# Final residual phase: the first of the two expert-output additions for three of the eight token groups moved from the Vector engine to GpSimd

A Trainium2 kernel in raw Bass, reviewed for correctness before it was run.

## The reference

~~~python
import numpy as np
import jax
import jax.numpy as jnp
def _softmax(x, axis=-1):
    return jax.nn.softmax(x, axis=axis)
def _gelu(x):
    return jax.nn.gelu(x, approximate=True)
def _silu(x):
    return jax.nn.silu(x)
def _sigmoid(x):
    return jax.nn.sigmoid(x)
def _layernorm(x, axis=-1, eps=1e-05):
    m = jnp.mean(x, axis=axis, keepdims=True)
    v = jnp.var(x, axis=axis, keepdims=True)
    return (x - m) / jnp.sqrt(v + eps)
def _scatter_add(tgt, idx, src, axis=0):
    return tgt.at[idx].add(src)
def _segment_sum(src, seg, n):
    return jax.ops.segment_sum(src, seg, n)
kernel_name = 'mk_recurrent_d1_jaxref_r8_870a1b'
def setup_inputs(seed: int=0):
    np.random.seed(seed)
    _w = jnp.asarray
    def _L0_attn_setup():
        import jax, jax.numpy as jnp
        import numpy as np
        N_HEADS = 16
        key = jax.random.key(seed)
        ks = jax.random.split(key, 5)
        B, S, D = (2, 256, 128)
        dk = D // N_HEADS
        std = float(np.sqrt(2.0 / (D + D)))
        x = jax.random.normal(ks[0], (B, S, D), dtype=jnp.float32)
        w_q = jax.random.normal(ks[1], (D, D), dtype=jnp.float32) * std
        w_k = jax.random.normal(ks[2], (dk, D), dtype=jnp.float32) * std
        w_v = jax.random.normal(ks[3], (dk, D), dtype=jnp.float32) * std
        w_out = jax.random.normal(ks[4], (D, D), dtype=jnp.float32) * std
        softmax_scale = jnp.ones((1,), dtype=jnp.float32) / jnp.sqrt(jnp.float32(dk))
        return {'x': x, 'w_q': w_q, 'w_k': w_k, 'w_v': w_v, 'w_out': w_out, 'softmax_scale': softmax_scale}
    _L0_attn_in = _L0_attn_setup()
    def _L0_ffn_setup():
        import jax, jax.numpy as jnp
        import numpy as np
        B, S, D = (1, 256, 128)
        I = 256
        E = 8
        K = 2
        LIMIT = 7.0
        ALPHA = 1.702
        EPS = 1e-05
        def _swiglu(h):
            x_glu = jnp.minimum(h[..., ::2], LIMIT)
            x_lin = jnp.clip(h[..., 1::2], -LIMIT, LIMIT)
            return x_glu * jax.nn.sigmoid(ALPHA * x_glu) * (x_lin + 1.0)
        def _moe(t, gate_w, gate_b, mlp1_w, mlp1_b, mlp2_w, mlp2_b):
            T = t.shape[0]
            logits = t @ gate_w + gate_b
            top_v, top_i = jax.lax.top_k(logits, K)
            probs = jax.nn.softmax(top_v, axis=-1)
            w = jnp.zeros((T, E), t.dtype).at[jnp.arange(T)[:, None], top_i].set(probs)
            def body(acc, ew):
                w1, b1, w2, b2, we = ew
                h = _swiglu(t @ w1 + b1)
                y = h @ w2 + b2
                return (acc + we[:, None] * y, None)
            acc0 = jnp.zeros((T, t.shape[1]), t.dtype)
            acc, _ = jax.lax.scan(body, acc0, (mlp1_w, mlp1_b, mlp2_w, mlp2_b, w.T))
            return acc
        key = jax.random.key(seed)
        ks = jax.random.split(key, 4)
        s = 0.02
        return {'x': jax.random.normal(ks[0], (B, S, D), jnp.float32), 'norm_scale': jnp.ones((D,), jnp.float32), 'gate_w': jax.random.normal(ks[1], (D, E), jnp.float32) * s, 'gate_b': jnp.zeros((E,), jnp.float32), 'mlp1_w': jax.random.normal(ks[2], (E, D, 2 * I), jnp.float32) * s, 'mlp1_b': jnp.zeros((E, 2 * I), jnp.float32), 'mlp2_w': jax.random.normal(ks[3], (E, I, D), jnp.float32) * s, 'mlp2_b': jnp.zeros((E, D), jnp.float32)}
    _L0_ffn_in = _L0_ffn_setup()
    _d = {'L0_attn_x': _L0_attn_in['x'], 'L0_attn_w_q': _L0_attn_in['w_q'], 'L0_attn_w_k': _L0_attn_in['w_k'], 'L0_attn_w_v': _L0_attn_in['w_v'], 'L0_attn_w_out': _L0_attn_in['w_out'], 'L0_attn_softmax_scale': _L0_attn_in['softmax_scale'], 'L0_ffn_norm_scale': _L0_ffn_in['norm_scale'], 'L0_ffn_gate_w': _L0_ffn_in['gate_w'], 'L0_ffn_gate_b': _L0_ffn_in['gate_b'], 'L0_ffn_mlp1_w': _L0_ffn_in['mlp1_w'], 'L0_ffn_mlp1_b': _L0_ffn_in['mlp1_b'], 'L0_ffn_mlp2_w': _L0_ffn_in['mlp2_w'], 'L0_ffn_mlp2_b': _L0_ffn_in['mlp2_b']}
    _x0 = _d['L0_attn_x']
    _d['L0_attn_x'] = jax.random.normal(jax.random.fold_in(jax.random.key(seed), 1), (16, 256, 128), dtype=_x0.dtype)
    del _x0
    return _d
def reference(L0_attn_x, L0_attn_w_q, L0_attn_w_k, L0_attn_w_v, L0_attn_w_out, L0_attn_softmax_scale, L0_ffn_norm_scale, L0_ffn_gate_w, L0_ffn_gate_b, L0_ffn_mlp1_w, L0_ffn_mlp1_b, L0_ffn_mlp2_w, L0_ffn_mlp2_b):
    def _L0_attn_ref(x, w_q, w_k, w_v, w_out, softmax_scale):
        import jax, jax.numpy as jnp
        import numpy as np
        N_HEADS = 16
        B, S, D = x.shape
        dk = D // N_HEADS
        q = (x @ w_q.T).reshape(B, S, N_HEADS, dk)
        k = x @ w_k.T
        v = x @ w_v.T
        scores = jnp.einsum('bshd,btd->bhst', q, k) * softmax_scale[0]
        attn = jax.nn.softmax(scores, axis=-1)
        out = jnp.einsum('bhst,btd->bshd', attn, v).reshape(B, S, D)
        return out @ w_out.T
    def _L0_ffn_ref(x, norm_scale, gate_w, gate_b, mlp1_w, mlp1_b, mlp2_w, mlp2_b):
        import jax, jax.numpy as jnp
        import numpy as np
        B, S, D = (1, 256, 128)
        I = 256
        E = 8
        K = 2
        LIMIT = 7.0
        ALPHA = 1.702
        EPS = 1e-05
        def _swiglu(h):
            x_glu = jnp.minimum(h[..., ::2], LIMIT)
            x_lin = jnp.clip(h[..., 1::2], -LIMIT, LIMIT)
            return x_glu * jax.nn.sigmoid(ALPHA * x_glu) * (x_lin + 1.0)
        def _moe(t, gate_w, gate_b, mlp1_w, mlp1_b, mlp2_w, mlp2_b):
            T = t.shape[0]
            logits = t @ gate_w + gate_b
            top_v, top_i = jax.lax.top_k(logits, K)
            probs = jax.nn.softmax(top_v, axis=-1)
            w = jnp.zeros((T, E), t.dtype).at[jnp.arange(T)[:, None], top_i].set(probs)
            def body(acc, ew):
                w1, b1, w2, b2, we = ew
                h = _swiglu(t @ w1 + b1)
                y = h @ w2 + b2
                return (acc + we[:, None] * y, None)
            acc0 = jnp.zeros((T, t.shape[1]), t.dtype)
            acc, _ = jax.lax.scan(body, acc0, (mlp1_w, mlp1_b, mlp2_w, mlp2_b, w.T))
            return acc
        Bx, Sx, Dx = x.shape
        ms = jnp.mean(x * x, axis=-1, keepdims=True)
        t = (x * jax.lax.rsqrt(ms + EPS) * norm_scale).reshape(Bx * Sx, Dx)
        y = _moe(t, gate_w, gate_b, mlp1_w, mlp1_b, mlp2_w, mlp2_b)
        return x + y.reshape(Bx, Sx, Dx)
    x = L0_attn_x
    xn = _layernorm(x, axis=-1)
    s = _L0_attn_ref(xn, L0_attn_w_q, L0_attn_w_k, L0_attn_w_v, L0_attn_w_out, L0_attn_softmax_scale)
    g = _silu(_L0_ffn_ref(xn, L0_ffn_norm_scale, L0_ffn_gate_w, L0_ffn_gate_b, L0_ffn_mlp1_w, L0_ffn_mlp1_b, L0_ffn_mlp2_w, L0_ffn_mlp2_b))
    x = x + s * g
    return x
_drawn_inputs = setup_inputs
def setup_inputs(seed=0):
    import zlib
    import numpy as np
    out = dict(_drawn_inputs(seed))
    spreads = {'L0_ffn_norm_scale': (1.0, 0.6),
     'L0_ffn_gate_b': (0.0, 0.8),
     'L0_ffn_mlp1_b': (0.0, 0.8),
     'L0_ffn_mlp2_b': (0.0, 0.8)}
    factors = {'L0_ffn_gate_w': 8.0, 'L0_ffn_mlp1_w': 8.0, 'L0_ffn_mlp2_w': 8.0}
    for name, (base, spread) in spreads.items():
        noise = np.random.default_rng([zlib.crc32(name.encode()), seed]).standard_normal(out[name].shape)
        drawn = base * np.exp(spread * noise) if base else spread * noise
        out[name] = jnp.asarray(drawn.astype(out[name].dtype))
    for name, factor in factors.items():
        out[name] = (out[name] * factor).astype(out[name].dtype)
    return out
~~~

## The kernel before

This version passed the check below.

Parts that the change does not touch are left out, as marked.

~~~python
from contextlib import ExitStack
import numpy as np
import concourse.bass as bass
from concourse import mybir
from concourse.alu_op_type import AluOpType as ALU
ACT = mybir.ActivationFunctionType
F32 = mybir.dt.float32
BF16 = mybir.dt.bfloat16
I32 = mybir.dt.int32
AX = mybir.AxisListType.X
P = 128
B, S, D = 16, 256, 128
HEADS = 16
DK = D // HEADS
TOKENS = B * S
TILES = TOKENS // P
GROUPS = TILES // 4
E, INNER, TOPK = 8, 256, 2
LIMIT, ALPHA, EPS = 7.0, 1.702, 1e-5
UNITS = 2 * B
HU = HEADS // 2
UCOLS = HU * S
CH = 8
KROWS = 9 * DK
MROW = 96
SORTED = TOPK * TOKENS // P + E
PAIRS = SORTED // 2
ROW = D + 4
BIG = 3.0e38
def replicated(ap, times, at):
    dims = [list(d) for d in ap.ap]
    return bass.AP(ap.tensor, ap.offset, dims[:at] + [[0, times]] + dims[at:])
def await_ge(eng, semaphore, value, passed):
    eng.wait_ge(semaphore, value)
    if not isinstance(value, int):
        eng.sem_inc(passed, 1)
def build(nc, x, wq, w24, wout, nscale, gate_b, w1, b1, w2, b2, scale, out):
    ctx = ExitStack()
    with ctx:
        def sb(name, shape, dt=F32):
            return ctx.enter_context(nc.sbuf_tensor(name, shape, dt))
        def sem(name):
            return ctx.enter_context(nc.semaphore(name))
        q_dram = nc.dram_tensor("q_dram", [B, 3, P, S], BF16, kind="Internal").ap()
        bias_dram = nc.dram_tensor("bias_dram", [3, E * 2 * INNER + E * D], BF16, kind="Internal").ap()
        sorted_dram = nc.dram_tensor("sorted_dram", [SORTED * P, ROW], F32, kind="Internal").ap()
        y_dram = nc.dram_tensor("y_dram", [TOPK * TOKENS + SORTED * P, D], F32, kind="Internal").ap()
        x_all = sb("x_all", [P, TILES, D])
        xn_all = sb("xn_all", [P, TILES, D])
        s_all = sb("s_all", [P, TILES, D])
        w1_sb = sb("w1_sb", [P, E * 2 * INNER])
# ... lines 52 to 106 left out
        eid_s = sb("eid_s", [P, 2, 10])
        eid_i = sb("eid_i", [1, 2, 10], I32)
        pf = probs[:, :, :, :].rearrange("p a b c -> p (a b c)")
        rt = s_all[:, 8:TILES, :].rearrange("p (i t) d -> p i (t d)", t=2)
        scan = w1_sb[:, 0:768].rearrange("p (i c) -> p i c", i=2)
        cmp_n = w1_sb[:, 768:1024].rearrange("p (e t) -> p e t", e=E)
        cmp_t = w1_sb[:, 1024:1600].rearrange("p (t e) -> p t e", e=E)
        cmp_s = w1_sb[:, 1600:1672]
        k_rest = pf[:, 4672:5184].rearrange("p (i t d) -> p i t d", i=2, d=DK)
        k_rows = pf[:, 5184:7232].bitcast(BF16).rearrange("p (t c) -> p t c", c=P)
        t_raw = sb("t_raw", [P, 2, D])
        r_col = sb("r_col", [P, 2, 1])
        pos_st = sb("pos_st", [P, 2, TOPK], I32)
        row_st = sb("row_st", [P, 2, TOPK, ROW])
        xs = sb("xs", [P, 4, 2, ROW])
        xT = pf[:, 0:512].rearrange("p (a c) -> p a c", a=2)
        glu = pf[:, 512:1536].rearrange("p (a c) -> p a c", a=2)
        lin = pf[:, 1536:2560].rearrange("p (a c) -> p a c", a=2)
        th = pf[:, 2560:3584].rearrange("p (a c) -> p a c", a=2)
        gt = pf[:, 3584:4608].rearrange("p (a c) -> p a c", a=2)
        hid = pf[:, 4608:5632].rearrange("p (a c) -> p a c", a=2)
        hT = pf[:, 5632:6144]
        ys = pf[:, 6144:7168].rearrange("p (a t c) -> p a t c", a=4, t=2)
        pad_at = sb("pad_at", [P, 4, 2])
        p_st = sb("p_st", [P, 4, 2])
        dest_i = sb("dest_i", [P, 4, 2], I32)
        yb = q_all[:, :].rearrange("p (a t c) -> p a t c", a=4, t=4)
        fb = qs[:, :, :].rearrange("p i c -> p (i c)").bitcast(F32).rearrange("p (a t d) -> p a t d", a=8, t=4)
        ps = ctx.enter_context(nc.psum_tensor("ps", [P, 8, 512], F32))
        ex_bank = [ps[:, 0, :], ps[:, 1, :], ps[:, 5, :]]
        mx_bank = [ps[:, 2, :], ps[:, 3, :], ps[:, 6, :]]
        BANKS = ((0, 1, 2, 0, 1, 2, 0, 1), (2, 0, 1, 2, 0, 1, 2, 1))
        pv_bank = ps[:, 4, :]
        key_bank = [ps[:, 6, :], ps[:, 7, :], pv_bank, ex_bank[2]]
        onT_ps, s_ps = ps[:, 7, 0:S], ps[:, 7, 0:2 * D]
        mT_ps = ps[:, 7, S:S + S // 2].bitcast(BF16)[0:3 * HU, :]
        names = """x_in0 x_in1 x_in2 x_in3 wp_in w_in w2_in w1_in w24_ok pad_in ident_ok krow_in const_in stat var_ok std_ok ms_ok rms_ok xn_ok xT_ps xT_sb q_ps q_sb kv_ps kv_sb
            krow_ok kst_ps kst_sb v_ok bias_ok bias_w bias_r dve ones_in
            qpart q_w0 q_w1 qs_in0 qs_in1 qs_in2 qs_in3 km_in0 km_in1 ke_in0 ke_in1 v_in0 v_in1
            max_ps max_ok mpart mT_ps mT_sb m_in0 m_in1 exp_ps exp_ok pv_ok oT_sb oT_ps inv_ok on_ok onT_ps onT_sb
            s_ps s_ok oh_ok rank_ps rank_sb e_ok e_exp route_ok prow pool_row scat0 scat1
            xs_in0 xs_in1 xs_in2 xs_in3 xsT_ps xsT_sb h_ps g_ok l_ok th_ok gt_ok hid_ok hT_ps hT_sb y_ps y_ok dest_ok p_ok y_out0 y_out1 y_out2 y_out3
            yb_in0 yb_in1 yb_in2 yb_in3 f_ok fth_ok fy_ok silu_ok so_ok o_ok out_done pool_passed sp_passed pe_passed""".split()
        m = {n: sem(n) for n in names}
        q_w = [m["q_w0"], m["q_w1"]]
        qs_in = [m[f"qs_in{i}"] for i in range(4)]
        km_in, ke_in, v_in = ([m[f"{n}_in{i}"] for i in range(2)] for n in ("km", "ke", "v"))
        m_in = [m["m_in0"], m["m_in1"]]
        xs_in = [m[f"xs_in{i}"] for i in range(4)]
        yb_in = [m[f"yb_in{i}"] for i in range(4)]
        scat = [m["scat0"], m["scat1"]]
        y_out = [m[f"y_out{i}"] for i in range(4)]
        x_in = [m[f"x_in{i}"] for i in range(4)]
        N_WP, N_W = 4, 5
        TURN_O_AT, PROJECT_AT, TURN_M_AT, TURN_ON_AT, VALUES_AT = 1, 1, 4, 7, (6, 7)
        EVAC_S_AT, EVAC_M_AT, EVAC_ON_AT = 2, 3, 7
        HALF_AT = 2
        NORM_AT = 2
        QT = TILES // 4
        def f_of(g):
            return fb[:, g % 4, :, :]
        def attention(eng, step):
            for u in range(-2, 4):
                step(u, u)
            with eng.Fori(1, UNITS // 4 - 1) as it:
                for r in range(4):
                    step(4 * it + r, 4 + r)
            for u in range(UNITS - 4, UNITS):
                step(u, u)
        def last_and_first(attend, expert):
            for i in range(3):
                attend(UNITS + i, UNITS + i)
                expert(i - 1, i - 1)
        def experts(eng, step):
            for q in range(2, 8):
                step(q, q)
            with eng.Fori(2, PAIRS // 4 - 1) as it:
                for r in range(4):
                    step(4 * it + r, 8 + r)
            for q in range(PAIRS - 4, PAIRS + 2):
                step(q, q)
        block = ctx.enter_context(nc.Block())
        @block.sync
        def _(sp):
            xv = x.rearrange("(t p) d -> p t d", p=P)
            for h in range(4):
                sp.dma_start(x_all[:, QT * h:QT * h + QT, :], xv[:, QT * h:QT * h + QT, :]).then_inc(x_in[h], 16)
            for dst, src in (
                (bias_in[:, 0:32], b1.rearrange("(p c) -> p c", p=P)),
                (bias_in[:, 32:40], b2.rearrange("(p c) -> p c", p=P)),
                (ns_row[:, :], nscale.rearrange("(a d) -> a d", a=1).to_broadcast([P, D])),
                (gb_row[:, :], gate_b.rearrange("(a d) -> a d", a=1).to_broadcast([P, E])),
                (wout_sb[:, :], wout),
            ):
                sp.dma_start(dst, src).then_inc(m["w_in"], 16)
            def load_q(u, n, g, gn):
                await_ge(sp, q_w[gn % 2], 32 * (g // 2) + 32, m["sp_passed"])
                if n >= 4:
                    await_ge(sp, m["exp_ps"], CH * (u - 3), m["sp_passed"])
                src = q_dram[bass.ds(2 * g + (n % 4) // 2, 1)].rearrange("a i (d h) s -> (a i d) (h s)", d=DK)
                src = src[:, (n % 2) * UCOLS:(n % 2 + 1) * UCOLS]
                sp.dma_start(qs[0:KROWS, n % 4, :], replicated(src, 3, 0)).then_inc(qs_in[n % 4], 16)
            def load_k(dst, b, s):
                sp.dma_start(dst, k_stack[:, bass.ds(b * S, S)]).then_inc(s, 16)
            def load_v(b, n):
                sp.dma_start(v_use[:, n % 2, :, :], v_all[:, bass.ds(2 * b, 2), :]).then_inc(v_in[n % 2], 16)
            await_ge(sp, m["ones_in"], 1, m["sp_passed"])
            for u in range(3):
                load_q(u, u, 0, 0)
            await_ge(sp, m["kst_sb"], 1, m["sp_passed"])
            await_ge(sp, m["v_ok"], 1, m["sp_passed"])
            load_k(k_max[:, 0, :], 0, km_in[0])
            load_k(k_max[:, 1, :], 1, km_in[1])
# ... lines 220 to 235 left out
            def turn(u, n):
                if n >= 0:
                    loads(u, n)
                if -1 <= n <= UNITS - 2:
                    await_ge(sp, m["mT_sb"], u + 2, m["sp_passed"])
                    sp.dma_start(qs[MROW:MROW + 3, (n + 1) % 4, :], m_T[:, (n + 1) % 2, :]
                                 ).then_inc(m_in[(n + 1) % 2], 16)
            def loads(u, n):
                if n + 3 < UNITS:
                    load_q(u + 3, n + 3, (u - n % 4) // 4 + (n % 4 + 3) // 4, n // 4 + (n % 4 + 3) // 4)
                if n % 2 == 0 and n // 2 + 2 < B:
                    await_ge(sp, m["max_ps"], CH * (u + 2), m["sp_passed"])
                    if n < 4:
                        sp.wait_ge(m["kst_sb"], 4)
                    load_k(k_max[:, (n // 2) % 2, :], (u - n % 2) // 2 + 2, km_in[(n // 2) % 2])
                if n % 2 == 0 and n // 2 + 1 < B:
                    if n >= 2:
                        await_ge(sp, m["exp_ps"], CH * u, m["sp_passed"])
                    load_k(k_exp[:, (n // 2 + 1) % 2, :], (u - n % 2) // 2 + 1, ke_in[(n // 2 + 1) % 2])
                if n % 2 == 1 and n // 2 + 1 < B:
                    if n >= 3:
                        await_ge(sp, m["pv_ok"], u - 1, m["sp_passed"])
                    else:
                        sp.wait_ge(m["v_ok"], 2)
# ... lines 260 to 277 left out
            for u in range(24, UNITS):
                turn(u, u)
            await_ge(sp, scat[0], 8 * TOPK * TILES, m["sp_passed"])
            await_ge(sp, scat[1], 8 * TOPK * TILES, m["sp_passed"])
            def load_sorted(q, n):
                if n >= 4:
                    await_ge(sp, m["xsT_ps"], q - 3, m["sp_passed"])
                    await_ge(sp, m["p_ok"], q - 3, m["sp_passed"])
                    await_ge(sp, m["dest_ok"], 3 * (q - 3), m["sp_passed"])
                sp.dma_start(xs[:, n % 4, :, :],
                             sorted_dram[bass.ds(q * 2 * P, 2 * P), :].rearrange("(t p) c -> p t c", p=P)
# ... lines 289 to 294 left out
            for r in range(4):
                await_ge(sp, y_out[r], 4 * SORTED, m["sp_passed"])
            yv = y_dram[0:TOPK * TOKENS, :].rearrange("(t p k) d -> p t (k d)", p=P, k=TOPK)
            ov = out.rearrange("(t p) d -> p t d", p=P)
            for g in range(4):
                sp.dma_start(yb[:, g, :, :], yv[:, 4 * g:4 * g + 4, :]).then_inc(yb_in[g], 16)
            for g in range(GROUPS):
                if g + 4 < GROUPS:
                    sp.wait_ge(m["f_ok"], g + 1)
                    sp.dma_start(yb[:, g, :, :], yv[:, 4 * g + 16:4 * g + 20, :]).then_inc(yb_in[g], 16)
                sp.wait_ge(m["o_ok"], g + 1)
                sp.dma_start(ov[:, 4 * g:4 * g + 4, :], x_all[:, 4 * g:4 * g + 4, :]).then_inc(m["out_done"], 16)
            await_ge(sp, m["out_done"], 16 * GROUPS, m["sp_passed"])
        @block.gpsimd
        def _(pool):
            gp = nc.gpsimd
            count = [0]
            def link(ins):
                count[0] += 1
                ins.then_inc(m["prow"], 1)
                await_ge(pool, m["prow"], count[0], m["pool_passed"])
            link(gp.memset(ones_f[:, :], 1.0))
            link(gp.affine_select(out=ident[:, :], in_=ones_f[:, :], compare_op=ALU.is_equal, fill=0.0, base=0,
# ... lines 318 to 343 left out
            def split_q(g, n):
                r = n % 2
                qv = q_all[:, bass.ds(g * 512, 512)]
                await_ge(pool, m["q_sb"], g + 1, m["pool_passed"])
                if n >= 2:
                    await_ge(pool, q_w[r], 32 * ((g - r) // 2), m["pool_passed"])
                gp.tensor_copy(q_parts[:, r, 0, :], qv).then_inc(m["qpart"], 1)
                await_ge(pool, m["qpart"], 4 * g + 1, m["pool_passed"])
                gp.tensor_tensor(q_rest[:, r, :], qv, q_parts[:, r, 0, :], ALU.subtract).then_inc(m["qpart"], 1)
                await_ge(pool, m["qpart"], 4 * g + 2, m["pool_passed"])
                gp.tensor_copy(q_parts[:, r, 1, :], q_rest[:, r, :]).then_inc(m["qpart"], 1)
                await_ge(pool, m["qpart"], 4 * g + 3, m["pool_passed"])
                gp.tensor_tensor(q_parts[:, r, 2, :], q_rest[:, r, :], q_parts[:, r, 1, :],
                                 ALU.subtract).then_inc(m["qpart"], 1)
                await_ge(pool, m["qpart"], 4 * g + 4, m["pool_passed"])
                for b in range(2):
                    gp.dma_start(q_dram[bass.ds(2 * g + b, 1)].rearrange("a i p s -> p (a i) s"),
                                 q_parts[:, r, :, b * S:(b + 1) * S]).then_inc(q_w[r], 16)
            PER = 6
            def scatter(t, n):
                r = n % 2
                done = PER * t
                if n >= 2:
                    await_ge(pool, scat[r], 32 * ((t - r) // 2), m["pool_passed"])
                gp.tensor_copy(r_col[:, r, :], lnb[:, 1, bass.ds(t, 1)]).then_inc(m["pool_row"], 1)
                gp.tensor_tensor(t_raw[:, r, :], xn_all[:, bass.ds(t, 1), :].rearrange("p a d -> p (a d)"),
                                 ns_row[:, :], ALU.mult).then_inc(m["pool_row"], 1)
                gp.tensor_copy(pos_st[:, r, :], pos_i[:, bass.ds(t, 1), :].rearrange("p a k -> p (a k)")
                               ).then_inc(m["pool_row"], 1)
                gp.tensor_copy(row_st[:, r, :, D:D + 2], meta[:, bass.ds(t, 1), :, :].rearrange("p a k c -> p (a k) c")
                               ).then_inc(m["pool_row"], 1)
                await_ge(pool, m["pool_row"], done + 4, m["pool_passed"])
                for k in range(TOPK):
                    gp.tensor_scalar(row_st[:, r, k, 0:D], t_raw[:, r, :], r_col[:, r, :], 1.0,
                                     ALU.mult, ALU.mult).then_inc(m["pool_row"], 1)
                await_ge(pool, m["pool_row"], done + PER, m["pool_passed"])
                for k in range(TOPK):
                    gp.indirect_dma_start(out=sorted_dram, out_offset=bass.IndirectOffsetOnAxis(ap=pos_st[:, r, k:k + 1], axis=0),
                                          in_=row_st[:, r, k, :], in_offset=None).then_inc(scat[r], 16)
            split_q(0, 0)
            split_q(1, 1)
            with pool.Fori(1, GROUPS // 2) as it:
                for h in range(2):
                    split_q(2 * it + h, 2 + h)
            await_ge(pool, m["route_ok"], 1, m["pool_passed"])
            await_ge(pool, m["pad_in"], 64, m["pool_passed"])
            await_ge(pool, m["w_in"], 16 * N_W, m["pool_passed"])
            for t in range(4):
                scatter(t, t)
            with pool.Fori(1, GROUPS - 1) as it:
                for r in range(4):
                    scatter(4 * it + r, 4 + r)
            for t in range(TILES - 4, TILES):
                scatter(t, t)
            def prepare(q, n):
                r = n % 4
                await_ge(pool, xs_in[r], 16 * ((q - r) // 4) + 16, m["pool_passed"])
                if n >= 4:
                    await_ge(pool, y_out[r], 32 * ((q - r) // 4), m["pool_passed"])
                gp.tensor_tensor(pad_at[:, r, :], xs[:, r, :, D + 2], tile_no[:, bass.ds(2 * q, 2)], ALU.mult
                                 ).then_inc(m["dest_ok"], 1)
                await_ge(pool, m["dest_ok"], 3 * q + 1, m["pool_passed"])
                gp.tensor_tensor(pad_at[:, r, :], xs[:, r, :, D], pad_at[:, r, :], ALU.add).then_inc(m["dest_ok"], 1)
                await_ge(pool, m["dest_ok"], 3 * q + 2, m["pool_passed"])
                if n >= 4:
                    await_ge(pool, m["y_ok"], 2 * (q - 3), m["pool_passed"])
                gp.tensor_copy(p_st[:, r, :], xs[:, r, :, D + 1]).then_inc(m["p_ok"], 1)
                gp.tensor_copy(dest_i[:, r, :], pad_at[:, r, :]).then_inc(m["dest_ok"], 1)
                await_ge(pool, m["dest_ok"], 3 * q + 3, m["pool_passed"])
            def send(q, n):
                r = n % 4
                await_ge(pool, m["y_ok"], 2 * q + 2, m["pool_passed"])
                for t in range(2):
                    gp.indirect_dma_start(out=y_dram, out_offset=bass.IndirectOffsetOnAxis(ap=dest_i[:, r, t:t + 1], axis=0),
                                          in_=ys[:, r, t, :], in_offset=None).then_inc(y_out[r], 16)
            for q in range(2):
                prepare(q, q)
            for q in range(2):
                send(q, q)
                prepare(q + 2, q + 2)
            with pool.Fori(1, PAIRS // 4) as it:
                for r in range(4):
                    send(4 * it + r - 2, 2 + r)
                    prepare(4 * it + r, 4 + r)
            for q in range(PAIRS - 2, PAIRS):
                send(q, q)
            for g in range(GROUPS):
                await_ge(pool, m["so_ok"], g + 1, m["pool_passed"])
                gp.tensor_tensor(x_all[:, 4 * g:4 * g + 4, :], x_all[:, 4 * g:4 * g + 4, :], f_of(g), ALU.add
                                 ).then_inc(m["o_ok"], 1)
        @block.scalar
        def _(act):
            sc = nc.scalar
            projections = (
                (ns_col[:, :], nscale.rearrange("(d a) -> d a", a=1)),
                (w24_sb[:, :], w24), (wq_sb[:, :], wq),
                (sc_col[:, :], scale.rearrange("(a d) -> a d", a=1).to_broadcast([P, 1])),
            )
            for dst, src in projections:
                act.dma_start(dst, src).then_inc(m["wp_in"], 16)
            def deviation(h):
                act.wait_ge(m["var_ok"], h + 1)
                sc.activation(lnb[:, 3, QT * h:QT * h + QT], lnb[:, 2, QT * h:QT * h + QT], ACT.Sqrt
                              ).then_inc(m["std_ok"], 1)
            def evac_xT(g):
                act.wait_ge(m["xT_ps"], g + 1)
                if g >= 2:
                    act.wait_ge(m["kv_ps"], g - 1)
                sc.activation(xnT[:, g % 2, :], ps[:, g % 2, :], ACT.Copy).then_inc(m["xT_sb"], 1)
            def evac_q(g):
                act.wait_ge(m["q_ps"], g + 1)
                sc.activation(q_all[:, g * 512:(g + 1) * 512], ps[:, 2 + g % 2, :], ACT.Identity,
                              scale=sc_col[:, 0:1]).then_inc(m["q_sb"], 1)
            def evac_kv(g):
                act.wait_ge(m["kv_ps"], g + 1)
                sc.activation(kvg[:, 4 * g:4 * g + 4, :], ps[:, 4 + g % 2, 0:96].rearrange("p (t c) -> p t c", t=4),
                              ACT.Copy).then_inc(m["kv_sb"], 1)
            def evac_kst(i):
                act.wait_ge(m["kst_ps"], i + 1)
                sc.activation(k_stack[:, i * 1024:(i + 1) * 1024], key_bank[i].bitcast(BF16),
                              ACT.Copy).then_inc(m["kst_sb"], 1)
            act.wait_ge(m["prow"], 1)
            sc.activation(root1[:, :], ones_f[:, 0:1], ACT.Sqrt)
            deviation(0)
            for g in range(GROUPS + 1):
                if g < GROUPS:
                    evac_xT(g)
                if g == 1:
                    act.wait_ge(m["wp_in"], 16 * N_WP)
                if g >= 1:
# ... lines 474 to 486 left out
            def step(u, n):
                if 0 <= n < UNITS:
                    between(u, n)
                    for k in range(CH):
                        act.wait_ge(m["exp_ps"], CH * u + k + 1)
                        if k == 0 and n >= 2:
                            act.wait_ge(m["pv_ok"], u - 1)
                        sc.activation(probs[:, n % 2, k, :], ex_bank[BANKS[n % 2][k]], ACT.Exp).then_inc(m["exp_ok"], 1)
                        if k == EVAC_S_AT:
                            evac_s(u, n)
                        if k == EVAC_M_AT and n <= UNITS - 2:
                            evac_m(u, n)
                        if k == EVAC_ON_AT:
# ... lines 500 to 524 left out
            def evac_on(u, n):
                if n % 2 == 1 and 0 <= n - 3 < UNITS:
                    act.wait_ge(m["onT_ps"], (u - 1) // 2)
                    sc.activation(o_nT[:, :], onT_ps, ACT.Copy).then_inc(m["onT_sb"], 1)
            def evac_s(u, n):
                if n % 2 == 0 and 0 <= n - 4 < UNITS:
                    act.wait_ge(m["s_ps"], (u - 2) // 2)
                    if n == 4:
# ... lines 533 to 564 left out
            for g in range(GROUPS):
                act.wait_ge(m["f_ok"], g + 1)
                sc.activation(fb[:, 4 + g % 4, :, :], f_of(g), ACT.Tanh, scale=0.5).then_inc(m["fth_ok"], 1)
        @block.tensor
        def _(pe):
# ... lines 570 to 707 left out
            def expert(q, n):
# ... lines 709 to 737 left out
                if 0 <= n < PAIRS:
                    if n >= 2:
                        pe.wait_ge(m["l_ok"], q - 1)
                    await_ge(pe, m["xsT_sb"], q + 1, m["pe_passed"])
                    for t in range(2):
                        e = pe.snap((packed[0] >> (3 * (2 * (n % 4) + t))) & (E - 1))
# ... lines 744 to 748 left out
                if 0 <= n - 2 < PAIRS:
                    if n - 2 >= 1:
                        pe.wait_ge(m["y_ok"], 2 * (q - 2))
                    await_ge(pe, m["hT_sb"], q - 1, m["pe_passed"])
                    for t in range(2):
                        e = pe.snap((packed[1] >> (3 * (2 * (n % 4) + t))) & (E - 1))
# ... lines 755 to 763 left out
        def _(dve):
# ... lines 765 to 814 left out
            def second_half():
                key_rows(1)
                link(ve.tensor_tensor(lnb[:, 6, :], mv[:, :, 1], rstd, ALU.mult))
                link(ve.tensor_tensor(lnb[:, 7, :], lnb[:, 6, :], rstd, ALU.mult))
                ve.tensor_scalar(lnb[:, 4, :], lnb[:, 7, :], EPS, None, ALU.add).then_inc(m["ms_ok"], 1)
                dve.wait_ge(m["w_in"], 16 * N_W)
                link(ve.tensor_copy(bias_parts[:, 0, :], bias_in[:, :]))
# ... lines 822 to 833 left out
            def best_two():
# ... lines 835 to 864 left out
                yield
                ve.tensor_tensor(oh_b[:, :], rt[:, 4, :], rt[:, 8, :], ALU.add).then_inc(m["oh_ok"], 1)
                dve.wait_ge(m["e_exp"], 1)
                mark(ve.tensor_scalar(rs[:, 6, :], rs[:, 5, :], 1.0, None, ALU.add))
# ... lines 869 to 873 left out
            def sorted_places():
# ... lines 875 to 907 left out
                yield
                mark(ve.tensor_tensor(t3(11), t3(10), over_t(nt[:, 5, 8:16]), ALU.add))
                yield
                for k, oh in enumerate((4, 8)):
                    mark(ve.tensor_tensor(t3(9), t3(oh), t3(11), ALU.mult))
                    yield
                    mark(ve.tensor_reduce(rs[:, 8 + k, :], t3(9), AX, ALU.add))
                    yield
                    ve.tensor_copy(pos_i[:, :, k], rs[:, 8 + k, :])
                mark(ve.tensor_tensor(cmp_t[:, :, :], replicated(tile_no[:, :], E, 2),
                                      replicated(nt[:, 3, 8:16], SORTED, 1), ALU.is_ge))
                yield
                mark(ve.tensor_reduce(cmp_s[:, :], cmp_t[:, :, :], AX, ALU.add))
                yield
                mark(ve.tensor_scalar(eid_f[:, 4:4 + SORTED], cmp_s[:, :], float(E - 1), None, ALU.min))
                yield
                for h, at in enumerate((4, 0)):
                    tiles8 = eid_f[:, at:at + 80].rearrange("p (i j) -> p i j", j=8)
                    mark(ve.tensor_tensor(eid_p[:, :, :], tiles8, replicated(pow8[:, :], 10, 1), ALU.mult))
                    yield
                    mark(ve.tensor_reduce(eid_s[:, h, :], eid_p[:, :, :], AX, ALU.add))
                    yield
                ve.tensor_copy(eid_i[:, :, :], eid_s[0:1, :, :]).then_inc(m["route_ok"], 1)
            routing = [best_two(), sorted_places()]
            def advance(part):
                dve.wait_ge(m["dve"], count[0])
                return next(part, True)
            def route(n, k):
                if n < 1:
                    advance(routing[0])
                elif n > 1 or k >= 4:
                    advance(routing[1])
            def normalise(u, n, stage):
                if not 0 <= n - 2 < UNITS:
                    return
                c = n % 2
                ov = pv_bank.rearrange("p (e t j d) -> p e t j d", e=2, t=2, j=4)
                if stage == 0:
# ... lines 946 to 948 left out
                    ve.reciprocal(inv_sum[:, c, :, :], pv_bank.rearrange("p (i j d) -> p i j d", i=4, j=4)[:, :, :, DK]
                                  ).then_inc(m["inv_ok"], 1)
                    return
                dve.wait_ge(m["inv_ok"], u - 1)
                if c == 0 and n >= 4:
                    dve.wait_ge(m["onT_ps"], (u - 2) // 2)
                for st in range(2):
# ... lines 956 to 959 left out
            def split_m(u, n, stage):
                r = n % 2
                mx = maxes[:, r, :, :]
                if stage == 0:
# ... lines 964 to 966 left out
                    ve.tensor_scalar(m_parts[:, r, :, 0, :], mx, -1.0, None, ALU.mult).then_inc(m["mpart"], 1)
                elif stage == 1:
                    dve.wait_ge(m["mpart"], 5 * u + 1)
                    ve.tensor_tensor(m_rest[:, r, 0, :, :], mx, m_parts[:, r, :, 0, :], ALU.add).then_inc(m["mpart"], 1)
                    dve.wait_ge(m["mpart"], 5 * u + 2)
                    ve.tensor_scalar(m_parts[:, r, :, 1, :], m_rest[:, r, 0, :, :], -1.0, None, ALU.mult
                                     ).then_inc(m["mpart"], 1)
                else:
                    dve.wait_ge(m["mpart"], 5 * u + 3)
                    ve.tensor_tensor(m_rest[:, r, 1, :, :], m_rest[:, r, 0, :, :], m_parts[:, r, :, 1, :], ALU.add
                                     ).then_inc(m["mpart"], 1)
                    dve.wait_ge(m["mpart"], 5 * u + 4)
                    ve.tensor_scalar(m_parts[:, r, :, 2, :], m_rest[:, r, 1, :, :], -1.0, None, ALU.mult
                                     ).then_inc(m["mpart"], 1)
            def step(u, n):
                if n + 2 < UNITS:
                    for k in range(CH):
                        st, j = k // 4, k % 4
                        dve.wait_ge(m["max_ps"], CH * (u + 2) + k + 1)
                        ve.tensor_reduce(maxes[:, n % 2, st, 2 * j:2 * j + 2],
                                         mx_bank[BANKS[n % 2][k]].rearrange("p (e t) -> p e t", e=2), AX, ALU.max
                                         ).then_inc(m["max_ok"], 1)
                        if n == -2 and k == HALF_AT:
                            second_half()
                        if n < 4 and (n > -2 or k > HALF_AT + 1):
                            route(n, k)
                        if k < 2 and n > -2:
                            split_m(u + 1, n + 1, k + 1)
                        if k in (NORM_AT, NORM_AT + 1):
                            normalise(u, n, k - NORM_AT)
                    split_m(u + 2, n + 2, 0)
                    if n == 3:
                        while not advance(routing[1]):
                            pass
                else:
                    if n == UNITS - 2:
                        split_m(u + 1, n + 1, 1)
                        split_m(u + 1, n + 1, 2)
                    normalise(u, n, 0)
                    normalise(u, n, 1)
            attention(dve, step)
            def expert(q, n):
                if not 0 <= n < PAIRS:
                    return
                r = n % 2
                hb = ps[:, 2 * r:2 * r + 2, :]
                g3 = glu[:, r, :].rearrange("p (t c) -> p t c", t=2)
                l3 = lin[:, r, :].rearrange("p (t c) -> p t c", t=2)
                dve.wait_ge(m["h_ps"], q + 1)
                if n == 0:
                    dve.wait_ge(m["pv_ok"], UNITS)
                if n >= 2:
                    dve.wait_ge(m["gt_ok"], q - 1)
                    dve.wait_ge(m["hid_ok"], q - 1)
                ve.tensor_scalar(g3, hb[:, :, 0:INNER], LIMIT, None, ALU.min).then_inc(m["g_ok"], 1)
                ve.tensor_scalar(l3, hb[:, :, INNER:], LIMIT, -LIMIT, ALU.min, ALU.max).then_inc(m["l_ok"], 1)
                dve.wait_ge(m["g_ok"], q + 1)
                dve.wait_ge(m["th_ok"], q + 1)
                ve.scalar_tensor_tensor(gt[:, r, :], th[:, r, :], 1.0, glu[:, r, :], ALU.add, ALU.mult).then_inc(m["gt_ok"], 1)
                dve.wait_ge(m["gt_ok"], q + 1)
                dve.wait_ge(m["l_ok"], q + 1)
                if n >= 2:
                    dve.wait_ge(m["hT_ps"], q - 1)
                ve.scalar_tensor_tensor(hid[:, r, :], lin[:, r, :], 1.0, gt[:, r, :], ALU.add, ALU.mult).then_inc(m["hid_ok"], 1)
            last_and_first(step, expert)
            experts(dve, expert)
            dve.wait_ge(m["s_ok"], B)
            def add_up(g, choice):
                f = f_of(g)
                if choice == 0:
                    dve.wait_ge(yb_in[g % 4], 16 * (g // 4) + 16)
                    if g >= 4:
                        dve.wait_ge(m["o_ok"], g - 3)
                    ve.tensor_tensor(f, xn_all[:, 4 * g:4 * g + 4, :], yb[:, g % 4, :, 0:D], ALU.add).then_inc(m["fy_ok"], 1)
                else:
                    dve.wait_ge(m["fy_ok"], g + 1)
                    ve.tensor_tensor(f, f, yb[:, g % 4, :, D:2 * D], ALU.add).then_inc(m["f_ok"], 1)
            add_up(0, 0)
            add_up(0, 1)
            for g in range(GROUPS):
                f = f_of(g)
                if g + 1 < GROUPS:
                    add_up(g + 1, 0)
                dve.wait_ge(m["f_ok"], g + 1)
                dve.wait_ge(m["fth_ok"], g + 1)
                ve.scalar_tensor_tensor(f, fb[:, 4 + g % 4, :, :], 1.0, f, ALU.add, ALU.mult).then_inc(m["silu_ok"], 1)
                if g + 1 < GROUPS:
                    add_up(g + 1, 1)
                dve.wait_ge(m["silu_ok"], g + 1)
                ve.tensor_tensor(f, f, s_all[:, 4 * g:4 * g + 4, :], ALU.mult).then_inc(m["so_ok"], 1)
def kernel(L0_attn_x, L0_attn_w_q, L0_attn_w_k, L0_attn_w_v, L0_attn_w_out, L0_attn_softmax_scale,
           L0_ffn_norm_scale, L0_ffn_gate_w, L0_ffn_gate_b, L0_ffn_mlp1_w, L0_ffn_mlp1_b, L0_ffn_mlp2_w,
           L0_ffn_mlp2_b):
    import concourse.bacc as bacc
    from concourse.bass_utils import run_bass_kernel_spmd
    order = [4 * j + 2 * c + e for c in range(2) for j in range(4) for e in range(2)]
    a = {}
    a["x"] = np.ascontiguousarray(L0_attn_x).reshape(TOKENS, D)
    wq = np.asarray(L0_attn_w_q).reshape(HEADS, DK, D)[order]
    a["wq"] = np.ascontiguousarray(wq.transpose(2, 1, 0).reshape(D, D))
    a["w24"] = np.ascontiguousarray(np.concatenate(
        [np.asarray(L0_ffn_gate_w), np.asarray(L0_attn_w_k).T, np.asarray(L0_attn_w_v).T], axis=1))
    wo = np.asarray(L0_attn_w_out).reshape(D, HEADS, DK)[:, order]
    a["wout"] = np.ascontiguousarray(wo.reshape(D, D).T)
    a["nscale"] = np.ascontiguousarray(L0_ffn_norm_scale)
    a["gate_b"] = np.ascontiguousarray(L0_ffn_gate_b)
    w1 = np.asarray(L0_ffn_mlp1_w).reshape(E, D, INNER, 2)
    a["w1"] = np.ascontiguousarray(w1.transpose(1, 0, 3, 2).reshape(D, E * 2 * INNER))
    a["b1"] = np.ascontiguousarray(np.asarray(L0_ffn_mlp1_b).reshape(E, INNER, 2).transpose(0, 2, 1).reshape(-1))
    w2 = np.asarray(L0_ffn_mlp2_w).reshape(E, 2, P, D)
    a["w2"] = np.ascontiguousarray(w2.transpose(2, 0, 1, 3).reshape(P, E * 2 * D))
    a["b2"] = np.ascontiguousarray(L0_ffn_mlp2_b).reshape(-1)
    a["scale"] = np.ascontiguousarray(L0_attn_softmax_scale)
    nc = bacc.Bacc("TRN2", target_bir_lowering=False, num_devices=1)
    arrays = {f"in_{k}": v for k, v in a.items()}
    args = [nc.dram_tensor(k, v.shape, mybir.dt.from_np(v.dtype), kind="ExternalInput").ap() for k, v in arrays.items()]
    out = nc.dram_tensor("out_0", (TOKENS, D), F32, kind="ExternalOutput").ap()
    build(nc, *args, out)
    res = run_bass_kernel_spmd(nc, [arrays], core_ids=[0])
    return res.results[0]["out_0"].reshape(B, S, D)
~~~

## The change

The closing phase combines normalised input, the two expert outputs, SiLU gating, the attention output and the residual, group by group, and the Vector engine carries most of that work. The change gives GpSimd the first addition, `xn_all + yb[..., 0:D]`, for groups 2, 4 and 6, issued two groups ahead of GpSimd's own residual add. A new semaphore `fp_ok` tells the Vector engine when such a sum is ready. The Vector engine's `fy_ok` count is adjusted to cover only the groups it still adds itself.

~~~diff
--- before.py
+++ after.py
@@ -145,9 +145,9 @@
             qpart q_w0 q_w1 qs_in0 qs_in1 qs_in2 qs_in3 km_in0 km_in1 ke_in0 ke_in1 v_in0 v_in1
             max_ps max_ok mpart mT_ps mT_sb m_in0 m_in1 exp_ps exp_ok pv_ok oT_sb oT_ps inv_ok on_ok onT_ps onT_sb
             s_ps s_ok oh_ok rank_ps rank_sb e_ok e_exp route_ok prow pool_row scat0 scat1
             xs_in0 xs_in1 xs_in2 xs_in3 xsT_ps xsT_sb h_ps g_ok l_ok th_ok gt_ok hid_ok hT_ps hT_sb y_ps y_ok dest_ok p_ok y_out0 y_out1 y_out2 y_out3
-            yb_in0 yb_in1 yb_in2 yb_in3 f_ok fth_ok fy_ok silu_ok so_ok o_ok out_done pool_passed sp_passed pe_passed""".split()
+            yb_in0 yb_in1 yb_in2 yb_in3 f_ok fth_ok fy_ok fp_ok silu_ok so_ok o_ok out_done pool_passed sp_passed pe_passed""".split()
         m = {n: sem(n) for n in names}
         q_w = [m["q_w0"], m["q_w1"]]
         qs_in = [m[f"qs_in{i}"] for i in range(4)]
         km_in, ke_in, v_in = ([m[f"{n}_in{i}"] for i in range(2)] for n in ("km", "ke", "v"))
@@ -162,8 +162,10 @@
         EVAC_S_AT, EVAC_M_AT, EVAC_ON_AT = 2, 3, 7
         HALF_AT = 2
         NORM_AT = 2
         QT = TILES // 4
+        def on_pool(g):
+            return g in (2, 4, 6)
         def f_of(g):
             return fb[:, g % 4, :, :]
         def attention(eng, step):
             for u in range(-2, 4):
@@ -427,8 +429,12 @@
                     prepare(4 * it + r, 4 + r)
             for q in range(PAIRS - 2, PAIRS):
                 send(q, q)
             for g in range(GROUPS):
+                if on_pool(g + 2):
+                    pool.wait_ge(yb_in[(g + 2) % 4], 16 * ((g + 2) // 4) + 16)
+                    gp.tensor_tensor(f_of(g + 2), xn_all[:, 4 * g + 8:4 * g + 12, :], yb[:, (g + 2) % 4, :, 0:D], ALU.add
+                                     ).then_inc(m["fp_ok"], 1)
                 await_ge(pool, m["so_ok"], g + 1, m["pool_passed"])
                 gp.tensor_tensor(x_all[:, 4 * g:4 * g + 4, :], x_all[:, 4 * g:4 * g + 4, :], f_of(g), ALU.add
                                  ).then_inc(m["o_ok"], 1)
         @block.scalar
@@ -1032,15 +1038,18 @@
             experts(dve, expert)
             dve.wait_ge(m["s_ok"], B)
             def add_up(g, choice):
                 f = f_of(g)
-                if choice == 0:
+                if choice == 0 and on_pool(g):
+                    dve.wait_ge(m["fp_ok"], g // 2)
+                elif choice == 0:
                     dve.wait_ge(yb_in[g % 4], 16 * (g // 4) + 16)
                     if g >= 4:
                         dve.wait_ge(m["o_ok"], g - 3)
                     ve.tensor_tensor(f, xn_all[:, 4 * g:4 * g + 4, :], yb[:, g % 4, :, 0:D], ALU.add).then_inc(m["fy_ok"], 1)
                 else:
-                    dve.wait_ge(m["fy_ok"], g + 1)
+                    if not on_pool(g):
+                        dve.wait_ge(m["fy_ok"], sum(not on_pool(i) for i in range(g + 1)))
                     ve.tensor_tensor(f, f, yb[:, g % 4, :, D:2 * D], ALU.add).then_inc(m["f_ok"], 1)
             add_up(0, 0)
             add_up(0, 1)
             for g in range(GROUPS):
~~~

## The check

The check is the build for the chip, then a run in the instruction-level simulator with its race detector on. The run must end, and the outputs must be finite and agree with the reference within bounds. The ways it can end:

A. it passes
B. a data race: two accesses to the same memory (SBUF, PSUM or DRAM) that nothing orders, a PSUM bank conflict among them
C. a semaphore race: a wait that different increments can meet, or an increment or clear that is not ordered with a wait and can change what the wait sees
D. deadlock or hang: instructions wait on each other for ever, whether the build finds the cycle, the simulator stops, or the run times out
E. NaN or inf turns up in an output or on the way
F. wrong values: finite, but they differ from the reference by more than the check allows
G. a read of memory that was never written or still holds another tile's data, or an access out of bounds
H. the build refuses the kernel: no space, an operand or instruction that the hardware rules do not allow, or a check of the builder such as low-precision accumulation
I. the chip stops the program with an error

## The review, before the run

`GROUPS` is 8. `on_pool` picks groups 2, 4 and 6, so GpSimd issues the new add at its loop indices 0, 2 and 4. The slot is `fb[:, g % 4]`: group 2 uses slot 2, group 4 slot 0, group 6 slot 2.

**Counts.**
- `fp_ok` rises to 1, 2, 3. The Vector engine waits `g // 2`, which is 1, 2, 3. Matches.
- `fy_ok` now rises only for groups 0, 1, 3, 5, 7. The sum gives waits of 1, 2, 3, 4, 5. Matches.
- The `yb_in[(g + 2) % 4]` waits are 16 on slot 2, 32 on slot 0 and 32 on slot 2. These are the right loads.
- The slice `4 * g + 8:4 * g + 12` is the four tiles of group g+2.

**Deadlock.**
- Group 4's add needs `so_ok` 2 and the reload of `yb` slot 0, which needs `f_ok` 1. The Vector engine asks for `fp_ok` 2 only in its trip 3.
- Group 6's add needs `so_ok` 4 and a reload behind `o_ok` 2 and `f_ok` 3. `fp_ok` 3 is wanted in trip 5.
- The remaining `o_ok` waits are 2 for group 5 and 4 for group 7, both reachable. No cycle.

**`yb`.** The Vector engine reads the second half of a GpSimd group with no direct `yb_in` wait. GpSimd waited on `yb_in` and then raised `fp_ok`, so the order carries over. The reload of slot 2 waits for `f_ok` 3, which follows `fp_ok` 1, so GpSimd's read of `yb` is finished.

**First write of `fb[:, 2]`, an alias of `qs`.** GpSimd has passed the last `y_ok` wait and `yb_in[2]`, well behind the attention reads of `qs`. Safe.

**Reuse of the `fb` slots.** The old code guarded this with `if g >= 4: dve.wait_ge(m["o_ok"], g - 3)`, because GpSimd's residual add reads `f_of(g - 4)`. For groups 4 and 6 that wait is gone, and the GpSimd branch has no substitute.
- Group 4: GpSimd reads slot 0 in its residual add of trip 0 (`o_ok` 1) and overwrites slot 0 in trip 2. It has waited on `so_ok` 2 and `yb_in[0]` 32.
- The Vector engine's work up to `so_ok` 2 never waits on `o_ok`; its `fp_ok` 1 precedes that residual add. The second load of slot 0 is issued after `f_ok` 1 and before SP's `o_ok` 1 wait. No path carries `o_ok` 1 back to GpSimd.
- Group 6: GpSimd reads slot 2 in trip 2 (`o_ok` 3) and overwrites it in trip 4. The second load of slot 2 carries only `o_ok` 2. `so_ok` 4 carries `fp_ok` 2, which is issued before the trip 2 residual add. `o_ok` 3 is not covered.
- The other users of the old slot, the tanh and the in-place products, are covered by `so_ok`.

Only GpSimd program order separates the old read from the new write. The Trainium skill's GPSIMD page says completion gates what waits on the semaphore and does not hold back the next Pool instruction. Both accesses fall on the same partitions, hence the same cores, so the values should be right on silicon and in a serial simulation.

The question is whether the race detector accepts queue order for a write after a read. Elsewhere the kernel waits even for same-engine dependencies. The expert step waits `dve.wait_ge(m["hid_ok"], q - 1)` before rewriting `lin`, whose old reader is a Vector instruction. GpSimd waits on `qpart` and `dest_ok` between its own elementwise steps. That points to a detector that wants a completion wait, though those waits may only be caution.

**Operands and numerics.** The tensors are fp32 in SBUF with matching [128, 4, 128] patterns and no PSUM operand. The addition order is unchanged. One more semaphore, about 112 in all, fits the 256.

Least trusted place: `gp.tensor_tensor(f_of(g + 2), ...)` at trips 2 and 4, with no `o_ok` wait before it.

A 0.36, B 0.56, C 0.02, D 0.02, E 0.01, F 0.01, G 0.01, H 0.01, I 0.00

Forecast: B

## The result

The version failed with a data race.

~~~text
RaceCondition: Single-core race (core 0)
WRITE(qs) without proper synchronization with prior op READ(qs) which is Pool instruction #555, but this WRITE is only synchronized with Pool instructions through #554.
Prior Instruction I-1423 :  PL TensorTensor wait:S[so_ok]>=1 out=[dt.float32@x_all_set:[[4096, 128], [1, 512]]] in=[dt.float32@x_all_set:[[4096, 128], [1, 512]], dt.float32@qs_set:[[4096, 128], [1, 512]]] op=AluOpType.add  update:S[o_ok]++1
Current Instruction I-1427 :  PL TensorTensor wait:S[yb_in0]>=32 out=[dt.float32@qs_set:[[4096, 128], [1, 512]]] in=[dt.float32@xn_all_set+2048:[[4096, 128], [1, 512]], dt.float32@q_all_set:[[4096, 128], [256, 4], [1, 128]]] op=AluOpType.add  update:S[fp_ok]++1
~~~

## The repair

A later version passed the same check. Against the failing version:

~~~diff
--- before.py
+++ after.py
@@ -426,18 +426,20 @@
             with pool.Fori(1, PAIRS // 4) as it:
                 for r in range(4):
                     send(4 * it + r - 2, 2 + r)
                     prepare(4 * it + r, 4 + r)
             for q in range(PAIRS - 2, PAIRS):
                 send(q, q)
             for g in range(GROUPS):
                 if on_pool(g + 2):
                     pool.wait_ge(yb_in[(g + 2) % 4], 16 * ((g + 2) // 4) + 16)
+                    if g >= 2:
+                        pool.wait_ge(m["o_ok"], g - 1)
                     gp.tensor_tensor(f_of(g + 2), xn_all[:, 4 * g + 8:4 * g + 12, :], yb[:, (g + 2) % 4, :, 0:D], ALU.add
                                      ).then_inc(m["fp_ok"], 1)
                 await_ge(pool, m["so_ok"], g + 1, m["pool_passed"])
                 gp.tensor_tensor(x_all[:, 4 * g:4 * g + 4, :], x_all[:, 4 * g:4 * g + 4, :], f_of(g), ALU.add
                                  ).then_inc(m["o_ok"], 1)
         @block.scalar
         def _(act):
             sc = nc.scalar
             projections = (
~~~

## Why

The tool names two GpSimd instructions and the buffer `qs`, which `fb` aliases.

- The prior one waits on `so_ok` 1, reads `x_all` and `qs` at offset 0 and raises `o_ok`. That is the residual add of trip 0, reading `f_of(0)`, slot 0.
- The current one waits on `yb_in0` 32, writes `qs` at offset 0 and raises `fp_ok`. Its `xn_all` offset is 2048. A group is 4 tiles of 128 columns, 512 elements, so 2048 is group 4. This is the new add at trip 2, writing `f_of(4)`, also slot 0 because `fb[:, g % 4]` wraps.

So the new add overwrites a slot that an earlier GpSimd instruction reads, and no wait that covers that read's completion lies between them. Before the change, the Vector engine wrote this slot behind `if g >= 4: dve.wait_ge(m["o_ok"], g - 3)`. For group 4 that is `o_ok` 1. The new branch, `if choice == 0 and on_pool(g):`, skips that wait for groups 4 and 6, and the GpSimd add waits only on `yb_in`.

What does reach GpSimd before trip 2 falls short. It has waited on `so_ok` 2. The Vector engine raises that after waiting on `fp_ok` 1, which covers the group 2 add issued in trip 0 just before the residual add. The reload of `yb` slot 0 follows `f_ok` 1 and is issued before SP waits on `o_ok` 1. Neither carries `o_ok` 1.

This fits "only synchronized with Pool instructions through #554", with the unsynchronised read at #555. In issue order the group 2 add is the elementwise instruction directly before that residual add. Reading #554 as that add is an inference from order, since the tool does not print it.

Group 6 has the same hole. Trip 4 rewrites slot 2, which the residual add of trip 2 (`o_ok` 3) reads. The second load of `yb` slot 2 carries only `o_ok` 2, and `so_ok` 4 carries only `fp_ok` 2. The tool stopped at the first pair, so it says nothing about this second one.

The repair is the two lines
`if g >= 2:`
`pool.wait_ge(m["o_ok"], g - 1)`
placed before the add. At trip 2 they wait for `o_ok` 1, at trip 4 for `o_ok` 3: the completions of the residual adds of groups 0 and 2. Written for group g+2, the value g-1 is the old `g - 3` restored on the engine that now does the write. At trip 0 no `o_ok` wait is needed, because group 2 is the first user of slot 2 in this phase. The awaited increments come from residual adds that GpSimd issued earlier, so the wait cannot block on later work.

This is a real ordering by completion, so it removes the reported race and does not merely hide it. The repaired version passed the check.

The `fp_ok` waits, the recounted `fy_ok` value and the `yb_in` values have no part in the fault and stay as they were.

The evidence does not settle whether the failing version would have produced correct values, since the run stopped at the race.

## On a chip

Probably only the checker objects: the read and the later write are GpSimd instructions over the same 128 partitions, and the Trainium skill's GPSIMD page says each core keeps its own 16 partitions and starts the next instruction as soon as its share of the current one is finished. The stale data measured on that page is for a read of partitions that a different core wrote, which is not this case. No chip run of this kernel is shown.

## The review in hindsight

The review was right. The step that decided it was following the removed wait `if g >= 4: dve.wait_ge(m["o_ok"], g - 3)` to the new writer and looking for another path that brings `o_ok` 1 to GpSimd. Its remark that `fp_ok` 1 "precedes that residual add" fits the boundary that the tool reported, one instruction short.

It left 0.36 on a pass because it was unsure whether queue order would satisfy the detector for a write after a read on one engine. The kernel's habit of completion waits, which it cited in `dve.wait_ge(m["hid_ok"], q - 1)`, pointed the right way. No real flaw shows in the trace, and its finding on group 6 agrees with the repair, which waits for `o_ok` 3 there.

## What to carry to other kernels

When an operation moves to another engine, list every wait that the old writer performed and show where the new writer gets each one. A slot whose last reader is an elementwise instruction on the new writer's own engine still needs a wait, direct or by another path, or an explicit drain that covers that reader's completion: this race detector did not accept GpSimd queue order for a write after a read. For each indirect path, work out the value that it really carries, because here `so_ok` stopped one instruction short of the read.
